# Deferring the last accumulation and the epilogue of each block product into the next product, with tile pools rearranged to suit

A Trainium2 kernel in Tile, reviewed for correctness before it was run.

## The reference

~~~python
import numpy as np
import jax
import jax.numpy as jnp
def _softmax(x, axis=-1):
    return jax.nn.softmax(x, axis=axis)
def _gelu(x):
    return jax.nn.gelu(x, approximate=True)
def _silu(x):
    return jax.nn.silu(x)
def _sigmoid(x):
    return jax.nn.sigmoid(x)
def _layernorm(x, axis=-1, eps=1e-05):
    m = jnp.mean(x, axis=axis, keepdims=True)
    v = jnp.var(x, axis=axis, keepdims=True)
    return (x - m) / jnp.sqrt(v + eps)
def _scatter_add(tgt, idx, src, axis=0):
    return tgt.at[idx].add(src)
def _segment_sum(src, seg, n):
    return jax.ops.segment_sum(src, seg, n)
kernel_name = 'mk_prb_d1_jaxref_r2_31404b'
def setup_inputs(seed: int=0):
    np.random.seed(seed)
    _w = jnp.asarray
    def _L0_attn_setup():
        import jax, jax.numpy as jnp
        import numpy as np
        D_MODEL = 1024
        NHEAD = 16
        LN_EPS = 1e-05
        key = jax.random.key(seed)
        ks = jax.random.split(key, 6)
        scale = 1.0 / np.sqrt(D_MODEL)
        return {'x': jax.random.normal(ks[0], (4, 2048, D_MODEL), dtype=jnp.float32), 'Wq': jax.random.normal(ks[1], (D_MODEL, D_MODEL), dtype=jnp.float32) * scale, 'Wv': jax.random.normal(ks[2], (D_MODEL, D_MODEL), dtype=jnp.float32) * scale, 'Wg': jax.random.normal(ks[3], (D_MODEL, D_MODEL), dtype=jnp.float32) * scale, 'Wo': jax.random.normal(ks[4], (D_MODEL, D_MODEL), dtype=jnp.float32) * scale, 'beta': jnp.full((NHEAD,), -0.2, dtype=jnp.float32), 'ln_g': jnp.ones((D_MODEL,), dtype=jnp.float32), 'ln_b': jnp.zeros((D_MODEL,), dtype=jnp.float32)}
    _L0_attn_in = _L0_attn_setup()
    def _L0_ffn_setup():
        import jax, jax.numpy as jnp
        import numpy as np
        B, S, D = (1, 512, 1024)
        E, K, F = (64, 8, 384)
        C = 128
        def _moe(x, router_w, w1, v1, w2):
            T = x.shape[0]
            logits = x @ router_w.T
            probs = jax.nn.softmax(logits, axis=-1)
            wts, idx = jax.lax.top_k(probs, K)
            wts = wts / jnp.sum(wts, axis=-1, keepdims=True)
            R = T * K
            e_flat = idx.reshape(-1)
            tok = jnp.arange(R) // K
            order = jnp.argsort(e_flat)
            e_s, tok_s = (e_flat[order], tok[order])
            w_s = wts.reshape(-1)[order]
            counts = jnp.bincount(e_flat, length=E)
            starts = jnp.cumsum(counts) - counts
            pos = jnp.arange(R) - starts[e_s]
            valid = pos < C
            pos_c = jnp.minimum(pos, C - 1)
            xg = jnp.zeros((E, C, D), x.dtype).at[e_s, pos_c].add(jnp.where(valid[:, None], x[tok_s], 0.0))
            h = jax.nn.silu(jnp.einsum('ecd,efd->ecf', xg, w1)) * jnp.einsum('ecd,efd->ecf', xg, v1)
            y = jnp.einsum('ecf,efd->ecd', h, w2)
            yr = y[e_s, pos_c] * jnp.where(valid, w_s, 0.0)[:, None]
            return jnp.zeros((T, D), x.dtype).at[tok_s].add(yr)
        key = jax.random.key(seed)
        k0, k1, k2, k3, k4 = jax.random.split(key, 5)
        return {'hidden_states': jax.random.normal(k0, (B, S, D), jnp.float32), 'router_w': jax.random.normal(k1, (E, D), jnp.float32) * 0.02, 'w1': jax.random.normal(k2, (E, F, D), jnp.float32) * 0.02, 'v1': jax.random.normal(k3, (E, F, D), jnp.float32) * 0.02, 'w2': jax.random.normal(k4, (E, F, D), jnp.float32) * 0.02}
    _L0_ffn_in = _L0_ffn_setup()
    _d = {'L0_attn_x': _L0_attn_in['x'], 'L0_attn_Wq': _L0_attn_in['Wq'], 'L0_attn_Wv': _L0_attn_in['Wv'], 'L0_attn_Wg': _L0_attn_in['Wg'], 'L0_attn_Wo': _L0_attn_in['Wo'], 'L0_attn_beta': _L0_attn_in['beta'], 'L0_attn_ln_g': _L0_attn_in['ln_g'], 'L0_attn_ln_b': _L0_attn_in['ln_b'], 'L0_ffn_router_w': _L0_ffn_in['router_w'], 'L0_ffn_w1': _L0_ffn_in['w1'], 'L0_ffn_v1': _L0_ffn_in['v1'], 'L0_ffn_w2': _L0_ffn_in['w2']}
    _x0 = _d['L0_attn_x']
    _d['L0_attn_x'] = jax.random.normal(jax.random.fold_in(jax.random.key(seed), 1), (4, 1024, 1024), dtype=_x0.dtype)
    del _x0
    return _d
def reference(L0_attn_x, L0_attn_Wq, L0_attn_Wv, L0_attn_Wg, L0_attn_Wo, L0_attn_beta, L0_attn_ln_g, L0_attn_ln_b, L0_ffn_router_w, L0_ffn_w1, L0_ffn_v1, L0_ffn_w2):
    def _L0_attn_ref(x, Wq, Wv, Wg, Wo, beta, ln_g, ln_b):
        import jax, jax.numpy as jnp
        import numpy as np
        D_MODEL = 1024
        NHEAD = 16
        LN_EPS = 1e-05
        B, S, D = x.shape
        H = NHEAD
        Dh = D // H
        q = (x @ Wq).reshape(B, S, H, Dh)
        v = (x @ Wv).reshape(B, S, H, Dh)
        lam = jax.nn.sigmoid(beta)[None, :, None]
        v_t = jnp.moveaxis(v, 1, 0)
        def step(prev, vt):
            new = lam * prev + vt
            return (new, new)
        _, rest = jax.lax.scan(step, v_t[0], v_t[1:])
        states = jnp.concatenate([v_t[:1], rest], axis=0)
        states = jnp.moveaxis(states, 0, 1)
        y = (q * states).reshape(B, S, D)
        mu = jnp.mean(y, axis=-1, keepdims=True)
        var = jnp.var(y, axis=-1, keepdims=True)
        y = (y - mu) * jax.lax.rsqrt(var + LN_EPS) * ln_g + ln_b
        gate = jax.nn.silu(x @ Wg)
        y = y * gate
        return y @ Wo
    def _L0_ffn_ref(hidden_states, router_w, w1, v1, w2):
        import jax, jax.numpy as jnp
        import numpy as np
        B, S, D = (1, 512, 1024)
        E, K, F = (64, 8, 384)
        C = 128
        def _moe(x, router_w, w1, v1, w2):
            T = x.shape[0]
            logits = x @ router_w.T
            probs = jax.nn.softmax(logits, axis=-1)
            wts, idx = jax.lax.top_k(probs, K)
            wts = wts / jnp.sum(wts, axis=-1, keepdims=True)
            R = T * K
            e_flat = idx.reshape(-1)
            tok = jnp.arange(R) // K
            order = jnp.argsort(e_flat)
            e_s, tok_s = (e_flat[order], tok[order])
            w_s = wts.reshape(-1)[order]
            counts = jnp.bincount(e_flat, length=E)
            starts = jnp.cumsum(counts) - counts
            pos = jnp.arange(R) - starts[e_s]
            valid = pos < C
            pos_c = jnp.minimum(pos, C - 1)
            xg = jnp.zeros((E, C, D), x.dtype).at[e_s, pos_c].add(jnp.where(valid[:, None], x[tok_s], 0.0))
            h = jax.nn.silu(jnp.einsum('ecd,efd->ecf', xg, w1)) * jnp.einsum('ecd,efd->ecf', xg, v1)
            y = jnp.einsum('ecf,efd->ecd', h, w2)
            yr = y[e_s, pos_c] * jnp.where(valid, w_s, 0.0)[:, None]
            return jnp.zeros((T, D), x.dtype).at[tok_s].add(yr)
        b, s, d = hidden_states.shape
        x = hidden_states.transpose(1, 0, 2).reshape(s * b, d)
        out = _moe(x, router_w, w1, v1, w2)
        return out.reshape(s, b, d).transpose(1, 0, 2)
    x = L0_attn_x
    xn = _layernorm(x, axis=-1)
    x = x + _L0_attn_ref(xn, L0_attn_Wq, L0_attn_Wv, L0_attn_Wg, L0_attn_Wo, L0_attn_beta, L0_attn_ln_g, L0_attn_ln_b) + _L0_ffn_ref(xn, L0_ffn_router_w, L0_ffn_w1, L0_ffn_v1, L0_ffn_w2)
    return x
_drawn_inputs = setup_inputs
def setup_inputs(seed=0):
    import zlib
    import numpy as np
    out = dict(_drawn_inputs(seed))
    spreads = {'L0_attn_beta': (-0.20000000298023224, 0.6),
     'L0_attn_ln_g': (1.0, 0.2),
     'L0_attn_ln_b': (0.0, 0.1)}
    factors = {'L0_ffn_router_w': 3.898, 'L0_ffn_w1': 3.554, 'L0_ffn_v1': 3.427, 'L0_ffn_w2': 3.444}
    for name, (base, spread) in spreads.items():
        noise = np.random.default_rng([zlib.crc32(name.encode()), seed]).standard_normal(out[name].shape)
        drawn = base * np.exp(spread * noise) if base else spread * noise
        out[name] = jnp.asarray(drawn.astype(out[name].dtype))
    for name, factor in factors.items():
        out[name] = (out[name] * factor).astype(out[name].dtype)
    return out
~~~

## The kernel before

This version passed the check below.

~~~python
from contextlib import ExitStack
import concourse.bass as bass
import concourse.tile as tile
from concourse import mybir
from concourse._compat import with_exitstack
from concourse.masks import make_identity
F32 = mybir.dt.float32
I32 = mybir.dt.int32
AF = mybir.ActivationFunctionType
ALU = mybir.AluOpType
AX = mybir.AxisListType
PSUM = bass.MemoryType.PSUM
DRAM = bass.MemoryType.DRAM
P = 128
B, S, D = 4, 1024, 1024
NTOK = B * S
KD = D // P
KH = KD // 2
SH = S // 2
NM = SH // P
E, K, F, C = 64, 8, 384, 128
KF = F // P
ROW = D + E
NROW = NTOK + C
EPS = 1e-5
EXP_MIN = -87.3
TAKEN = -1.0e30
NSLOT = 7
BLOCKS = ((0, 0), (1, 0), (1, 1), (0, 1))
def left_sums(eng, t):
    eng.tensor_tensor(t[:, 4], t[:, 3], t[:, 2], ALU.add)
    eng.tensor_tensor(t[:, 5], t[:, 4], t[:, 0], ALU.subtract)
    eng.tensor_tensor(t[:, 3], t[:, 0], t[:, 3], ALU.subtract)
    eng.tensor_tensor(t[:, 6], t[:, 1], t[:, 5], ALU.subtract)
def right_sums(eng, blocks, new):
    t3 = blocks["T3"] = new("T3")
    eng.tensor_tensor(t3, blocks["B22"], blocks["B12"], ALU.subtract)
    t1 = blocks["T1"] = blocks.pop("B12")
    eng.tensor_tensor(t1, t1, blocks["B11"], ALU.subtract)
    t2 = blocks["T2"] = new("T2")
    eng.tensor_tensor(t2, blocks["B22"], t1, ALU.subtract)
    t4 = blocks["T4"] = new("T4")
    eng.tensor_tensor(t4, blocks["B21"], t2, ALU.subtract)
def product(nc, psum, pool, lhs, blocks, c11, c12, c22, name):
    def acc(ps, slot, right, start, stop):
        for k in range(KH):
            nc.tensor.matmul(
                ps,
                lhsT=lhs[:, slot, k, :],
                rhs=blocks[right][:, k, :],
                start=start and k == 0,
                stop=stop and k == KH - 1,
                skip_group_check=True,
            )
    def copied(ps, part):
        t = pool.tile([P, SH], F32, tag="sc", name=f"sc{part}_{name}")
        nc.scalar.copy(t, ps)
        return t
    a = psum.tile([P, SH], F32, tag="a", name=f"pa_{name}")
    acc(a, 0, "B11", True, True)
    s1 = copied(a, 1)
    b = psum.tile([P, SH], F32, tag="b", name=f"pb_{name}")
    acc(b, 1, "B21", True, True)
    nc.vector.tensor_tensor(c11, b, s1, ALU.add)
    c = psum.tile([P, SH], F32, tag="c", name=f"pc_{name}")
    acc(c, 4, "T1", True, True)
    s5 = copied(c, 5)
    acc(a, 5, "T2", False, True)
    s2 = copied(a, 2)
    acc(c, 6, "B22", False, True)
    nc.vector.tensor_tensor(c12, c, s2, ALU.add)
    acc(a, 3, "T3", False, True)
    nc.vector.tensor_tensor(c22, a, s5, ALU.add)
    acc(a, 2, "T4", False, True)
    return a
@with_exitstack
def kernel_body(
    ctx: ExitStack,
    tc: tile.TileContext,
    x: bass.AP,
    wq: bass.AP,
    wv: bass.AP,
    wg: bass.AP,
    wo: bass.AP,
    beta: bass.AP,
    ln_g: bass.AP,
    ln_b: bass.AP,
    router: bass.AP,
    w1: bass.AP,
    v1: bass.AP,
    w2: bass.AP,
    out: bass.AP,
):
    nc = tc.nc
    const = ctx.enter_context(tc.tile_pool(name="const", bufs=1))
    dram = ctx.enter_context(tc.tile_pool(name="dram", bufs=1, space=DRAM))
    rows = dram.tile([NROW, ROW], F32, name="rows")
    gated = dram.tile([B, NM, P, 4, KH, P], F32, name="gated")
    wsum = dram.tile([3, NM, P, NSLOT, KH, P], F32, name="wsum")
    ident = const.tile([P, P], F32, name="ident")
    make_identity(nc, ident)
    idx = const.tile([P, E], I32, name="idx")
    attn_and_routing(
        tc, const, ident, rows, gated, wsum, idx, x, (wv, wq, wg), beta, ln_g, ln_b, router, out
    )
    experts_and_output(tc, ident, rows, gated, idx, wo, w1, v1, w2, out)
@with_exitstack
def attn_and_routing(
    ctx, tc, const, ident, rows, gated, wsum, idx, x, wvqg, beta, ln_g, ln_b, router, out
):
    nc = tc.nc
    xpool = ctx.enter_context(tc.tile_pool(name="x", bufs=4))
    quarter = ctx.enter_context(tc.tile_pool(name="quarter", bufs=8))
    wpool = ctx.enter_context(tc.tile_pool(name="attn_w", bufs=2))
    one = ctx.enter_context(tc.tile_pool(name="one", bufs=1))
    line = ctx.enter_context(tc.tile_pool(name="line", bufs=5))
    scratch = ctx.enter_context(tc.tile_pool(name="scratch", bufs=4))
    small = ctx.enter_context(tc.tile_pool(name="small", bufs=2))
    ps_p = ctx.enter_context(tc.tile_pool(name="ps_p", bufs=2, space=PSUM))
    ps_t = ctx.enter_context(tc.tile_pool(name="ps_t", bufs=1, space=PSUM))
    ps_r = ctx.enter_context(tc.tile_pool(name="ps_r", bufs=1, space=PSUM))
    lam = one.tile([P, KD], F32, name="lam")
    nc.scalar.dma_start(out=lam, in_=beta)
    nc.scalar.activation(lam, lam, AF.Sigmoid)
    g_sb = one.tile([P, KD], F32, name="g_sb")
    nc.scalar.dma_start(out=g_sb, in_=ln_g)
    b_sb = one.tile([P, KD], F32, name="b_sb")
    nc.scalar.dma_start(out=b_sb, in_=ln_b)
    r_sb = one.tile([P, KD, E], F32, name="r_sb")
    nc.scalar.dma_start(out=r_sb, in_=router)
    eps = one.tile([P, 1], F32, name="eps")
    nc.gpsimd.memset(eps, EPS)
    mean_w = one.tile([P, P], F32, name="mean_w")
    nc.gpsimd.memset(mean_w, 1.0 / D)
    zero = line.tile([P, D], F32, tag="line", name="zero")
    nc.vector.memset(zero, 0.0)
    nc.gpsimd.dma_start(out=rows[NTOK:NROW, 0:D], in_=zero)
    nc.gpsimd.dma_start(out=rows[NTOK:NROW, D:ROW], in_=zero[:, 0:E])
    nc.gpsimd.dma_start(out=out[NTOK:NROW, :], in_=zero)
    key_i = line.tile([E, S], I32, tag="line", name="key_i")
    nc.gpsimd.iota(key_i, pattern=[[-B, S]], base=0, channel_multiplier=0)
    key0 = one.tile([E, S], F32, name="key0")
    nc.vector.tensor_copy(key0, key_i)
    best = one.tile([E, C], F32, name="best")
    nc.vector.memset(best, 0.0)
    quarters = {}
    sels = {}
    def prep(b, h):
        blocks = quarters.setdefault(b, {})
        xs = []
        mv = small.tile([P, NM, 2], F32, tag="mv", name=f"mv_{b}_{h}")
        for j in range(NM):
            t = xpool.tile([P, D], F32, tag="x", name=f"x_{b}_{h}_{j}")
            r0 = b * S + h * SH + j * P
            nc.sync.dma_start(out=t, in_=x[r0 : r0 + P, :])
            st = small.tile([P, 2, 6], F32, tag="st", name=f"st_{b}_{h}_{j}")
            for i in range(2):
                nc.vector.bn_stats(st[:, i, :], t[:, i * 512 : (i + 1) * 512])
            nc.vector.bn_aggr(mv[:, j, :], st)
            xs.append(t)
        rs = small.tile([P, NM], F32, tag="rs", name=f"rs_{b}_{h}")
        nc.scalar.activation(rs, mv[:, :, 1], AF.Sqrt, bias=eps)
        nc.vector.reciprocal(rs, rs)
        for i in range(2):
            blocks[f"B{i + 1}{h + 1}"] = quarter.tile(
                [P, KH, SH], F32, tag="quarter", name=f"xT_{b}_{h}_{i}"
            )
        for j, t in enumerate(xs):
            nc.vector.tensor_scalar(
                t, t, mv[:, j, 0:1], rs[:, j : j + 1], ALU.subtract, ALU.mult
            )
            r0 = b * S + h * SH + j * P
            nc.gpsimd.dma_start(out=rows[r0 : r0 + P, 0:D], in_=t)
            for i in range(2):
                pt = ps_t.tile([P, KH, P], F32, tag="t", name=f"pt_{b}_{h}_{j}_{i}")
                for k in range(KH):
                    c = i * KH + k
                    nc.tensor.transpose(pt[:, k, :], t[:, c * P : (c + 1) * P], ident)
                nc.scalar.copy(blocks[f"B{i + 1}{h + 1}"][:, :, j * P : (j + 1) * P], pt)
    def route(b, h):
        blocks = quarters[b]
        lg = ps_r.tile([P, NM, E], F32, tag="r", name=f"lg_{b}_{h}")
        for i in range(2):
            for j in range(NM):
                for k in range(KH):
                    nc.tensor.matmul(
                        lg[:, j, :],
                        lhsT=blocks[f"B{i + 1}{h + 1}"][:, k, j * P : (j + 1) * P],
                        rhs=r_sb[:, i * KH + k, :],
                        start=(i == 0 and j == 0 and k == 0),
                        stop=(i == 1 and j == NM - 1 and k == KH - 1),
                        skip_group_check=True,
                    )
        wide = [P, NM, E]
        mx = small.tile([P, NM], F32, tag="mx", name=f"mx_{b}_{h}")
        nc.vector.tensor_reduce(mx, lg, AX.X, ALU.max)
        sh = small.tile(wide, F32, tag="sh", name=f"sh_{b}_{h}")
        nc.vector.tensor_tensor(sh, lg, mx.unsqueeze(2).to_broadcast(wide), ALU.subtract)
        nc.vector.tensor_scalar(sh, sh, EXP_MIN, None, ALU.max)
        sel = small.tile(wide, F32, tag="sel", name=f"sel_{b}_{h}")
        for j in range(NM):
            top = small.tile([P, K], F32, tag="top", name=f"top_{b}_{h}_{j}")
            nc.vector.max(top, sh[:, j, :])
            nc.vector.match_replace(sel[:, j, :], top, sh[:, j, :], TAKEN)
        nc.vector.tensor_tensor(sel, sel, sh, ALU.is_lt)
        nc.scalar.activation(sh, sh, AF.Exp)
        nc.vector.tensor_tensor(sh, sh, sel, ALU.mult)
        sm = small.tile([P, NM], F32, tag="sm", name=f"sm_{b}_{h}")
        nc.vector.tensor_reduce(sm, sh, AX.X, ALU.add)
        nc.vector.reciprocal(sm, sm)
        nc.vector.tensor_tensor(sh, sh, sm.unsqueeze(2).to_broadcast(wide), ALU.mult)
        r0 = b * S + h * SH
        nc.gpsimd.dma_start(
            out=rows[r0 : r0 + SH, D:ROW].rearrange("(j p) e -> p j e", p=P), in_=sh
        )
        sels[b, h] = sel
    def take(b):
        cur = one.tile([E, C + S], F32, tag="cur", name=f"cur_{b}")
        for h in range(2):
            sT = ps_r.tile([E, SH], F32, tag="r", name=f"sT_{b}_{h}")
            for j in range(NM):
                nc.tensor.transpose(
                    sT[:, j * P : (j + 1) * P], sels[b, h][:, j, :], ident
                )
            cols = slice(h * SH, (h + 1) * SH)
            nc.vector.scalar_tensor_tensor(
                cur[:, C + h * SH : C + (h + 1) * SH],
                key0[:, cols],
                float(NTOK - b),
                sT,
                ALU.add,
                ALU.mult,
            )
        nc.vector.tensor_copy(cur[:, 0:C], best)
        for r in range(C // 8):
            eight = best[:, r * 8 : r * 8 + 8]
            nc.vector.max(eight, cur)
            if r < C // 8 - 1:
                nc.vector.match_replace(cur, eight, cur, 0.0)
    def sums(b):
        right_sums(
            nc.vector,
            quarters[b],
            lambda n: quarter.tile([P, KH, SH], F32, tag="quarter", name=f"x{n}_{b}"),
        )
    def load_block(to, w, i, c0, n):
        nc.sync.dma_start(
            out=to,
            in_=w[i * SH : (i + 1) * SH, c0 : c0 + n].rearrange("(k p) n -> p k n", p=P),
        )
    def weights(b, w, m):
        t = wpool.tile([P, NSLOT, KH, P], F32, tag="w", name=f"w_{b}_{w}_{m}")
        if b == 0:
            for slot, (i, o) in enumerate(BLOCKS):
                load_block(t[:, slot], wvqg[w], i, o * SH + m * P, P)
            left_sums(nc.gpsimd, t)
            nc.sync.dma_start(out=wsum[w, m], in_=t)
        else:
            nc.sync.dma_start(out=t, in_=wsum[w, m])
        return t
    H0, H1 = slice(0, SH), slice(SH, S)
    def states(b, m):
        lo = line.tile([P, S], F32, tag="line", name=f"lo_{b}_{m}")
        hi = line.tile([P, S], F32, tag="line", name=f"hi_{b}_{m}")
        c21 = product(
            nc, ps_p, scratch, weights(b, 0, m), quarters[b],
            lo[:, H0], lo[:, H1], hi[:, H1], f"v_{b}_{m}",
        )
        def scan(to, of, c, initial):
            decay = lam[:, c : c + 1].to_broadcast([P, to.shape[-1]])
            nc.vector.tensor_tensor_scan(to, decay, of, initial, ALU.mult, ALU.add)
        scan(lo, lo, m, 0.0)
        scan(hi[:, H0], c21, m + KH, 0.0)
        scan(hi[:, H1], hi[:, H1], m + KH, hi[:, SH - 1 : SH])
        return lo, hi
    for h in range(2):
        prep(0, h)
        route(0, h)
    sums(0)
    for b in range(B):
        nc.sync.dma_start(out=out[b * S : (b + 1) * S, :], in_=x[b * S : (b + 1) * S, :])
        y = one.tile([P, KD, S], F32, tag="y", name=f"y_{b}")
        shift = one.tile([P, S], F32, tag="shift", name=f"shift_{b}")
        sum1 = one.tile([P, S], F32, tag="sum1", name=f"sum1_{b}")
        sum2 = one.tile([P, S], F32, tag="sum2", name=f"sum2_{b}")
        def all_channels(t, h, name):
            ps = ps_r.tile([P, SH], F32, tag="r", name=name)
            nc.tensor.matmul(
                ps, lhsT=mean_w, rhs=t[:, h * SH : (h + 1) * SH], start=True, stop=True
            )
            return ps
        for m in range(NM):
            lo, hi = states(b, m)
            c21 = product(
                nc, ps_p, scratch, weights(b, 1, m), quarters[b],
                y[:, m, H0], y[:, m, H1], y[:, m + KH, H1], f"q_{b}_{m}",
            )
            nc.vector.tensor_tensor(y[:, m + KH, H0], c21, hi[:, H0], ALU.mult)
            nc.vector.tensor_tensor(y[:, m, :], y[:, m, :], lo, ALU.mult)
            nc.vector.tensor_tensor(y[:, m + KH, H1], y[:, m + KH, H1], hi[:, H1], ALU.mult)
            if m == 0:
                nc.gpsimd.tensor_tensor(sum1, y[:, 0, :], y[:, KH, :], ALU.add)
                for h, cols in enumerate((H0, H1)):
                    ps = all_channels(sum1, h, f"sh_{b}_{h}")
                    nc.scalar.activation(shift[:, cols], ps, AF.Copy, scale=float(NM))
            for i, c in enumerate((m, m + KH)):
                nc.vector.tensor_tensor(y[:, c, :], y[:, c, :], shift, ALU.subtract)
                sq = line.tile([P, S], F32, tag="line", name=f"sq_{b}_{c}")
                if m == 0 and i == 0:
                    nc.scalar.activation(sum2, y[:, c, :], AF.Square)
                    continue
                nc.scalar.activation(sq, y[:, c, :], AF.Square)
                nc.gpsimd.tensor_tensor(sum2, sum2, sq, ALU.add)
                nc.gpsimd.tensor_tensor(
                    sum1, y[:, 0, :] if m == 0 else sum1, y[:, c, :], ALU.add
                )
            if m == 0 and b + 1 < B:
                prep(b + 1, 0)
                route(b + 1, 0)
        mean = one.tile([P, S], F32, tag="shift", name=f"mean_{b}")
        rstd = one.tile([P, S], F32, tag="rstd", name=f"rstd_{b}")
        for h, cols in enumerate((H0, H1)):
            ps = all_channels(sum1, h, f"mean_{b}_{h}")
            nc.scalar.copy(mean[:, cols], ps)
        nc.scalar.activation(rstd, mean, AF.Square)
        for h, cols in enumerate((H0, H1)):
            ps = all_channels(sum2, h, f"var_{b}_{h}")
            nc.vector.tensor_tensor(rstd[:, cols], ps, rstd[:, cols], ALU.subtract)
        nc.scalar.activation(rstd, rstd, AF.Sqrt, bias=eps)
        nc.vector.reciprocal(rstd, rstd)
        for m in range(NM):
            if m == NM - 1 and b + 1 < B:
                prep(b + 1, 1)
                route(b + 1, 1)
                sums(b + 1)
            lo = line.tile([P, S], F32, tag="line", name=f"glo_{b}_{m}")
            hi = line.tile([P, S], F32, tag="line", name=f"ghi_{b}_{m}")
            c21 = product(
                nc, ps_p, scratch, weights(b, 2, m), quarters[b],
                lo[:, H0], lo[:, H1], hi[:, H1], f"g_{b}_{m}",
            )
            nc.scalar.activation(hi[:, H0], c21, AF.Silu)
            nc.scalar.activation(lo, lo, AF.Silu)
            nc.scalar.activation(hi[:, H1], hi[:, H1], AF.Silu)
            for i, (c, gate) in enumerate(((m, lo), (m + KH, hi))):
                yc = y[:, c, :]
                nc.vector.tensor_tensor(yc, yc, mean, ALU.subtract)
                nc.vector.scalar_tensor_tensor(
                    yc, yc, g_sb[:, c : c + 1], rstd, ALU.mult, ALU.mult
                )
                nc.vector.scalar_tensor_tensor(
                    yc, yc, b_sb[:, c : c + 1], gate, ALU.add, ALU.mult
                )
                for h in range(2):
                    slot = (0, 1)[i] if h == 0 else (3, 2)[i]
                    nc.gpsimd.dma_start(
                        out=gated[b, :, :, slot, m, :].rearrange("u p j -> p u j"),
                        in_=yc[:, h * SH : (h + 1) * SH].rearrange("p (u j) -> p u j", u=NM),
                    )
        take(b)
    kT = ps_r.tile([P, E], F32, tag="r", name="kT")
    nc.tensor.transpose(kT, best, ident[0:E, 0:E])
    spare_i = small.tile([P, 1], I32, tag="spare_i", name="spare_i")
    nc.gpsimd.iota(spare_i, pattern=[[0, 1]], base=NTOK - NTOK // B, channel_multiplier=1)
    spare = small.tile([P, 1], F32, tag="spare", name="spare")
    nc.vector.tensor_copy(spare, spare_i)
    t_i = small.tile([P, E], I32, tag="t_i", name="t_i")
    nc.vector.tensor_scalar(t_i, kT, -1.0, float(NTOK), ALU.mult, ALU.add)
    b_i = small.tile([P, E], I32, tag="b_i", name="b_i")
    nc.vector.tensor_scalar(b_i, t_i, B - 1, 10, ALU.bitwise_and, ALU.logical_shift_left)
    s_i = small.tile([P, E], I32, tag="s_i", name="s_i")
    nc.vector.tensor_scalar(s_i, t_i, 2, None, ALU.logical_shift_right)
    r_f = small.tile([P, E], F32, tag="r_f", name="r_f")
    nc.vector.tensor_tensor(r_f, b_i, s_i, ALU.add)
    empty = small.tile([P, E], F32, tag="empty", name="empty")
    nc.vector.tensor_scalar(empty, kT, 0.0, spare, ALU.is_equal, ALU.mult)
    nc.vector.tensor_tensor(idx, r_f, empty, ALU.add)
@with_exitstack
def experts_and_output(ctx, tc, ident, rows, gated, idx, wo, w1, v1, w2, out):
    nc = tc.nc
    wpool = ctx.enter_context(tc.tile_pool(name="exp_w", bufs=6))
    opool = ctx.enter_context(tc.tile_pool(name="out_w", bufs=1))
    ypool = ctx.enter_context(tc.tile_pool(name="gated", bufs=2))
    xpool = ctx.enter_context(tc.tile_pool(name="xg", bufs=2))
    work = ctx.enter_context(tc.tile_pool(name="work", bufs=2))
    scratch = ctx.enter_context(tc.tile_pool(name="o_scratch", bufs=4))
    ps_p = ctx.enter_context(tc.tile_pool(name="ps_o", bufs=1, space=PSUM))
    ps_t = ctx.enter_context(tc.tile_pool(name="ps_et", bufs=1, space=PSUM))
    ps_h = ctx.enter_context(tc.tile_pool(name="ps_eh", bufs=1, space=PSUM))
    ps_y = ctx.enter_context(tc.tile_pool(name="ps_ey", bufs=2, space=PSUM))
    def load(e):
        ts = []
        for n, w in (("w1", w1), ("v1", v1), ("w2", w2)):
            t = wpool.tile([P, KD * F], F32, tag="w", name=f"{n}_{e}")
            nc.sync.dma_start(out=t, in_=w[e])
            ts.append(t)
        return [
            t.rearrange("p (k f) -> p k f", k=k) for t, k in zip(ts, (KD, KD, KF))
        ]
    def gather(e):
        xg = xpool.tile([P, ROW], F32, tag="xg", name=f"xg_{e}")
        nc.gpsimd.indirect_dma_start(
            out=xg,
            out_offset=None,
            in_=rows,
            in_offset=bass.IndirectOffsetOnAxis(ap=idx[:, e : e + 1], axis=0),
        )
        wt = work.tile([P, 1], F32, tag="wt", name=f"wt_{e}")
        nc.gpsimd.tensor_copy(wt, xg[:, D + e : D + e + 1])
        return xg, wt
    def turned(e, xg):
        xT = work.tile([P, KD, P], F32, tag="xgT", name=f"xgT_{e}")
        for h in range(2):
            pt = ps_t.tile([P, 4, P], F32, tag="t", name=f"ept_{e}_{h}")
            for q in range(4):
                k = h * 4 + q
                nc.tensor.transpose(pt[:, q, :], xg[:, k * P : (k + 1) * P], ident)
            nc.scalar.copy(xT[:, h * 4 : h * 4 + 4, :], pt)
        return xT
    def hidden(e, xT, t1, tv):
        ph = []
        for n, w in enumerate((t1, tv)):
            ps = ps_h.tile([P, F], F32, tag=f"h{n}", name=f"h{n}_{e}")
            for k in range(KD):
                nc.tensor.matmul(
                    ps, lhsT=xT[:, k, :], rhs=w[:, k, :], start=(k == 0), stop=(k == KD - 1)
                )
            ph.append(ps)
        act = work.tile([P, F], F32, tag="act", name=f"act_{e}")
        nc.scalar.activation(act, ph[0], AF.Silu)
        nc.vector.tensor_tensor(act, act, ph[1], ALU.mult)
        return act
    def output(e, wt, act, t2):
        hT = work.tile([P, KF, P], F32, tag="hT", name=f"hT_{e}")
        pt = ps_t.tile([P, KF, P], F32, tag="t", name=f"hpt_{e}")
        for j in range(KF):
            nc.tensor.transpose(pt[:, j, :], act[:, j * P : (j + 1) * P], ident)
        nc.vector.tensor_copy(hT, pt)
        ys = xpool.tile([P, D], F32, tag="ys", name=f"ys_{e}")
        for h in range(2):
            cols = slice(h * 512, (h + 1) * 512)
            ps = ps_y.tile([P, 512], F32, tag="y", name=f"y_{e}_{h}")
            for j in range(KF):
                nc.tensor.matmul(
                    ps, lhsT=hT[:, j, :], rhs=t2[:, j, cols], start=(j == 0), stop=(j == KF - 1)
                )
            nc.vector.tensor_scalar(ys[:, cols], ps, wt, None, ALU.mult)
        nc.gpsimd.indirect_dma_start(
            out=out,
            out_offset=bass.IndirectOffsetOnAxis(ap=idx[:, e : e + 1], axis=0),
            in_=ys,
            in_offset=None,
            compute_op=ALU.add,
        )
    wo_b = {}
    def wo_block(name):
        return opool.tile([P, KH, SH], F32, tag=f"wo_{name}", name=f"wo_{name}")
    def load_block(to, w, i, c0, n):
        nc.sync.dma_start(
            out=to,
            in_=w[i * SH : (i + 1) * SH, c0 : c0 + n].rearrange("(k p) n -> p k n", p=P),
        )
    def load_wo():
        for name, (i, o) in zip(("B11", "B21", "B22", "B12"), BLOCKS):
            wo_b[name] = wo_block(name)
            load_block(wo_b[name], wo, i, o * SH, SH)
        right_sums(nc.vector, wo_b, wo_block)
    def load_gated(u):
        t = ypool.tile([P, NSLOT, KH, P], F32, tag="gated", name=f"gated_{u}")
        nc.sync.dma_start(out=t[:, 0:4], in_=gated[u // NM, u % NM])
        return t
    def project(u, t):
        b, m = u // NM, u % NM
        left_sums(nc.vector, t)
        lo = xpool.tile([P, D], F32, tag="o", name=f"olo_{u}")
        hi = xpool.tile([P, D], F32, tag="o", name=f"ohi_{u}")
        c21 = product(
            nc, ps_p, scratch, t, wo_b, lo[:, 0:SH], lo[:, SH:D], hi[:, SH:D], f"o_{u}"
        )
        nc.scalar.copy(hi[:, 0:SH], c21)
        for h, o in enumerate((lo, hi)):
            r0 = b * S + h * SH + m * P
            nc.gpsimd.dma_start(out=out[r0 : r0 + P, :], in_=o, accum_op=ALU.add)
    loaded, gathered = {}, {}
    def fetch(e):
        if e < E:
            loaded[e], gathered[e] = load(e), gather(e)
    units = B * NM
    per = E // units
    fetch(0)
    load_wo()
    y_next = load_gated(0)
    fetch(1)
    turn = turned(0, gathered[0][0])
    before = None
    for e in range(E):
        act = hidden(e, turn, loaded[e][0], loaded[e][1])
        fetch(e + 2)
        if e + 1 < E:
            turn = turned(e + 1, gathered[e + 1][0])
        if before is not None:
            output(*before)
        before = (e, gathered.pop(e)[1], act, loaded.pop(e)[2])
        if e % per == per - 1:
            u = e // per
            t, y_next = y_next, load_gated(u + 1) if u + 1 < units else None
            project(u, t)
    output(*before)
def kernel(**inputs):
    import numpy as np
    import concourse.bacc as bacc
    from concourse.bass_utils import run_bass_kernel_spmd
    a = {name: np.asarray(v) for name, v in inputs.items()}
    def channels(v):
        return v.reshape(KD, P).T
    def up(w):
        return w.reshape(E, F, KD, P).transpose(0, 3, 2, 1).reshape(E, P, KD * F)
    beta = a["L0_attn_beta"]
    given = {
        "x": a["L0_attn_x"].reshape(NTOK, D),
        "wq": a["L0_attn_Wq"],
        "wv": a["L0_attn_Wv"],
        "wg": a["L0_attn_Wg"],
        "wo": a["L0_attn_Wo"],
        "beta": channels(np.repeat(beta, D // beta.shape[0])),
        "ln_g": channels(a["L0_attn_ln_g"]),
        "ln_b": channels(a["L0_attn_ln_b"]),
        "router": a["L0_ffn_router_w"].reshape(E, KD, P).transpose(2, 1, 0),
        "w1": up(a["L0_ffn_w1"]),
        "v1": up(a["L0_ffn_v1"]),
        "w2": a["L0_ffn_w2"].reshape(E, KF, P, D).transpose(0, 2, 1, 3).reshape(E, P, KF * D),
    }
    nc = bacc.Bacc("TRN2", target_bir_lowering=False, num_devices=1)
    arrays, args = {}, []
    for name, v in given.items():
        v = np.ascontiguousarray(v)
        arrays[f"in_{name}_dram"] = v
        args.append(
            nc.dram_tensor(
                f"in_{name}_dram", v.shape, mybir.dt.from_np(v.dtype), kind="ExternalInput"
            ).ap()
        )
    args.append(nc.dram_tensor("out_0_dram", (NROW, D), F32, kind="ExternalOutput").ap())
    with tile.TileContext(nc) as tc:
        kernel_body(tc, *args)
    r = run_bass_kernel_spmd(nc, [arrays], core_ids=[0])
    return r.results[0]["out_0_dram"][0:NTOK].reshape(B, S, D)
~~~

## The change

Each block product ends with a matmul group that must wait for the Vector engine to read the running sum, which leaves the Tensor engine idle. The change makes `product` return that last group and its epilogue as a function. The next product calls the function after its own first two groups, so independent matmuls fill the wait. A ninth quarter buffer keeps the delayed operands and the next batch's first blocks resident together, and the index temporaries move into existing tags to pay for it.

~~~diff
--- before.py
+++ after.py
@@ -40,9 +40,9 @@
     t2 = blocks["T2"] = new("T2")
     eng.tensor_tensor(t2, blocks["B22"], t1, ALU.subtract)
     t4 = blocks["T4"] = new("T4")
     eng.tensor_tensor(t4, blocks["B21"], t2, ALU.subtract)
-def product(nc, psum, pool, lhs, blocks, c11, c12, c22, name):
+def product(nc, psum, pool, lhs, blocks, c11, c12, c22, then, before, name):
     def acc(ps, slot, right, start, stop):
         for k in range(KH):
             nc.tensor.matmul(
                 ps,
@@ -60,8 +60,10 @@
     acc(a, 0, "B11", True, True)
     s1 = copied(a, 1)
     b = psum.tile([P, SH], F32, tag="b", name=f"pb_{name}")
     acc(b, 1, "B21", True, True)
+    if before is not None:
+        before()
     nc.vector.tensor_tensor(c11, b, s1, ALU.add)
     c = psum.tile([P, SH], F32, tag="c", name=f"pc_{name}")
     acc(c, 4, "T1", True, True)
     s5 = copied(c, 5)
@@ -70,10 +72,12 @@
     acc(c, 6, "B22", False, True)
     nc.vector.tensor_tensor(c12, c, s2, ALU.add)
     acc(a, 3, "T3", False, True)
     nc.vector.tensor_tensor(c22, a, s5, ALU.add)
-    acc(a, 2, "T4", False, True)
-    return a
+    def rest():
+        acc(a, 2, "T4", False, True)
+        then(a)
+    return rest
 @with_exitstack
 def kernel_body(
     ctx: ExitStack,
     tc: tile.TileContext,
@@ -109,9 +113,9 @@
     ctx, tc, const, ident, rows, gated, wsum, idx, x, wvqg, beta, ln_g, ln_b, router, out
 ):
     nc = tc.nc
     xpool = ctx.enter_context(tc.tile_pool(name="x", bufs=4))
-    quarter = ctx.enter_context(tc.tile_pool(name="quarter", bufs=8))
+    quarter = ctx.enter_context(tc.tile_pool(name="quarter", bufs=9))
     wpool = ctx.enter_context(tc.tile_pool(name="attn_w", bufs=2))
     one = ctx.enter_context(tc.tile_pool(name="one", bufs=1))
     line = ctx.enter_context(tc.tile_pool(name="line", bufs=5))
     scratch = ctx.enter_context(tc.tile_pool(name="scratch", bufs=4))
@@ -258,26 +262,16 @@
         else:
             nc.sync.dma_start(out=t, in_=wsum[w, m])
         return t
     H0, H1 = slice(0, SH), slice(SH, S)
-    def states(b, m):
-        lo = line.tile([P, S], F32, tag="line", name=f"lo_{b}_{m}")
-        hi = line.tile([P, S], F32, tag="line", name=f"hi_{b}_{m}")
-        c21 = product(
-            nc, ps_p, scratch, weights(b, 0, m), quarters[b],
-            lo[:, H0], lo[:, H1], hi[:, H1], f"v_{b}_{m}",
-        )
-        def scan(to, of, c, initial):
-            decay = lam[:, c : c + 1].to_broadcast([P, to.shape[-1]])
-            nc.vector.tensor_tensor_scan(to, decay, of, initial, ALU.mult, ALU.add)
-        scan(lo, lo, m, 0.0)
-        scan(hi[:, H0], c21, m + KH, 0.0)
-        scan(hi[:, H1], hi[:, H1], m + KH, hi[:, SH - 1 : SH])
-        return lo, hi
+    def scan(to, of, c, initial):
+        decay = lam[:, c : c + 1].to_broadcast([P, to.shape[-1]])
+        nc.vector.tensor_tensor_scan(to, decay, of, initial, ALU.mult, ALU.add)
     for h in range(2):
         prep(0, h)
         route(0, h)
     sums(0)
+    left = None
     for b in range(B):
         nc.sync.dma_start(out=out[b * S : (b + 1) * S, :], in_=x[b * S : (b + 1) * S, :])
         y = one.tile([P, KD, S], F32, tag="y", name=f"y_{b}")
         shift = one.tile([P, S], F32, tag="shift", name=f"shift_{b}")
@@ -288,36 +282,79 @@
             nc.tensor.matmul(
                 ps, lhsT=mean_w, rhs=t[:, h * SH : (h + 1) * SH], start=True, stop=True
             )
             return ps
+        def states(m, left):
+            lo = line.tile([P, S], F32, tag="line", name=f"lo_{b}_{m}")
+            hi = line.tile([P, S], F32, tag="line", name=f"hi_{b}_{m}")
+            def then(c21):
+                scan(lo, lo, m, 0.0)
+                scan(hi[:, H0], c21, m + KH, 0.0)
+                scan(hi[:, H1], hi[:, H1], m + KH, hi[:, SH - 1 : SH])
+            left = product(
+                nc, ps_p, scratch, weights(b, 0, m), quarters[b],
+                lo[:, H0], lo[:, H1], hi[:, H1], then, left, f"v_{b}_{m}",
+            )
+            return lo, hi, left
+        def queries(m, lo, hi, left):
+            def then(c21):
+                nc.vector.tensor_tensor(y[:, m + KH, H0], c21, hi[:, H0], ALU.mult)
+                nc.vector.tensor_tensor(y[:, m, :], y[:, m, :], lo, ALU.mult)
+                nc.vector.tensor_tensor(y[:, m + KH, H1], y[:, m + KH, H1], hi[:, H1], ALU.mult)
+                if m == 0:
+                    nc.gpsimd.tensor_tensor(sum1, y[:, 0, :], y[:, KH, :], ALU.add)
+                    for h, cols in enumerate((H0, H1)):
+                        ps = all_channels(sum1, h, f"sh_{b}_{h}")
+                        nc.scalar.activation(shift[:, cols], ps, AF.Copy, scale=float(NM))
+                for i, c in enumerate((m, m + KH)):
+                    nc.vector.tensor_tensor(y[:, c, :], y[:, c, :], shift, ALU.subtract)
+                    if m == 0 and i == 0:
+                        nc.scalar.activation(sum2, y[:, c, :], AF.Square)
+                        continue
+                    sq = line.tile([P, S], F32, tag="line", name=f"sq_{b}_{c}")
+                    nc.scalar.activation(sq, y[:, c, :], AF.Square)
+                    nc.gpsimd.tensor_tensor(sum2, sum2, sq, ALU.add)
+                    nc.gpsimd.tensor_tensor(
+                        sum1, y[:, 0, :] if m == 0 else sum1, y[:, c, :], ALU.add
+                    )
+            return product(
+                nc, ps_p, scratch, weights(b, 1, m), quarters[b],
+                y[:, m, H0], y[:, m, H1], y[:, m + KH, H1], then, left, f"q_{b}_{m}",
+            )
+        def gates(m, left):
+            lo = line.tile([P, S], F32, tag="line", name=f"glo_{b}_{m}")
+            hi = line.tile([P, S], F32, tag="line", name=f"ghi_{b}_{m}")
+            def then(c21):
+                nc.scalar.activation(hi[:, H0], c21, AF.Silu)
+                nc.scalar.activation(lo, lo, AF.Silu)
+                nc.scalar.activation(hi[:, H1], hi[:, H1], AF.Silu)
+                for i, (c, gate) in enumerate(((m, lo), (m + KH, hi))):
+                    yc = y[:, c, :]
+                    nc.vector.tensor_tensor(yc, yc, mean, ALU.subtract)
+                    nc.vector.scalar_tensor_tensor(
+                        yc, yc, g_sb[:, c : c + 1], rstd, ALU.mult, ALU.mult
+                    )
+                    nc.vector.scalar_tensor_tensor(
+                        yc, yc, b_sb[:, c : c + 1], gate, ALU.add, ALU.mult
+                    )
+                    for h in range(2):
+                        slot = (0, 1)[i] if h == 0 else (3, 2)[i]
+                        nc.gpsimd.dma_start(
+                            out=gated[b, :, :, slot, m, :].rearrange("u p j -> p u j"),
+                            in_=yc[:, h * SH : (h + 1) * SH].rearrange("p (u j) -> p u j", u=NM),
+                        )
+            return product(
+                nc, ps_p, scratch, weights(b, 2, m), quarters[b],
+                lo[:, H0], lo[:, H1], hi[:, H1], then, left, f"g_{b}_{m}",
+            )
         for m in range(NM):
-            lo, hi = states(b, m)
-            c21 = product(
-                nc, ps_p, scratch, weights(b, 1, m), quarters[b],
-                y[:, m, H0], y[:, m, H1], y[:, m + KH, H1], f"q_{b}_{m}",
-            )
-            nc.vector.tensor_tensor(y[:, m + KH, H0], c21, hi[:, H0], ALU.mult)
-            nc.vector.tensor_tensor(y[:, m, :], y[:, m, :], lo, ALU.mult)
-            nc.vector.tensor_tensor(y[:, m + KH, H1], y[:, m + KH, H1], hi[:, H1], ALU.mult)
-            if m == 0:
-                nc.gpsimd.tensor_tensor(sum1, y[:, 0, :], y[:, KH, :], ALU.add)
-                for h, cols in enumerate((H0, H1)):
-                    ps = all_channels(sum1, h, f"sh_{b}_{h}")
-                    nc.scalar.activation(shift[:, cols], ps, AF.Copy, scale=float(NM))
-            for i, c in enumerate((m, m + KH)):
-                nc.vector.tensor_tensor(y[:, c, :], y[:, c, :], shift, ALU.subtract)
-                sq = line.tile([P, S], F32, tag="line", name=f"sq_{b}_{c}")
-                if m == 0 and i == 0:
-                    nc.scalar.activation(sum2, y[:, c, :], AF.Square)
-                    continue
-                nc.scalar.activation(sq, y[:, c, :], AF.Square)
-                nc.gpsimd.tensor_tensor(sum2, sum2, sq, ALU.add)
-                nc.gpsimd.tensor_tensor(
-                    sum1, y[:, 0, :] if m == 0 else sum1, y[:, c, :], ALU.add
-                )
+            lo, hi, left = states(m, left)
+            left = queries(m, lo, hi, left)
             if m == 0 and b + 1 < B:
                 prep(b + 1, 0)
                 route(b + 1, 0)
+        left()
+        left = None
         mean = one.tile([P, S], F32, tag="shift", name=f"mean_{b}")
         rstd = one.tile([P, S], F32, tag="rstd", name=f"rstd_{b}")
         for h, cols in enumerate((H0, H1)):
             ps = all_channels(sum1, h, f"mean_{b}_{h}")
@@ -332,48 +369,26 @@
             if m == NM - 1 and b + 1 < B:
                 prep(b + 1, 1)
                 route(b + 1, 1)
                 sums(b + 1)
-            lo = line.tile([P, S], F32, tag="line", name=f"glo_{b}_{m}")
-            hi = line.tile([P, S], F32, tag="line", name=f"ghi_{b}_{m}")
-            c21 = product(
-                nc, ps_p, scratch, weights(b, 2, m), quarters[b],
-                lo[:, H0], lo[:, H1], hi[:, H1], f"g_{b}_{m}",
-            )
-            nc.scalar.activation(hi[:, H0], c21, AF.Silu)
-            nc.scalar.activation(lo, lo, AF.Silu)
-            nc.scalar.activation(hi[:, H1], hi[:, H1], AF.Silu)
-            for i, (c, gate) in enumerate(((m, lo), (m + KH, hi))):
-                yc = y[:, c, :]
-                nc.vector.tensor_tensor(yc, yc, mean, ALU.subtract)
-                nc.vector.scalar_tensor_tensor(
-                    yc, yc, g_sb[:, c : c + 1], rstd, ALU.mult, ALU.mult
-                )
-                nc.vector.scalar_tensor_tensor(
-                    yc, yc, b_sb[:, c : c + 1], gate, ALU.add, ALU.mult
-                )
-                for h in range(2):
-                    slot = (0, 1)[i] if h == 0 else (3, 2)[i]
-                    nc.gpsimd.dma_start(
-                        out=gated[b, :, :, slot, m, :].rearrange("u p j -> p u j"),
-                        in_=yc[:, h * SH : (h + 1) * SH].rearrange("p (u j) -> p u j", u=NM),
-                    )
+            left = gates(m, left)
         take(b)
+    left()
     kT = ps_r.tile([P, E], F32, tag="r", name="kT")
     nc.tensor.transpose(kT, best, ident[0:E, 0:E])
-    spare_i = small.tile([P, 1], I32, tag="spare_i", name="spare_i")
+    spare_i = small.tile([P, 1], I32, tag="rs", name="spare_i")
     nc.gpsimd.iota(spare_i, pattern=[[0, 1]], base=NTOK - NTOK // B, channel_multiplier=1)
-    spare = small.tile([P, 1], F32, tag="spare", name="spare")
+    spare = small.tile([P, 1], F32, tag="mx", name="spare")
     nc.vector.tensor_copy(spare, spare_i)
-    t_i = small.tile([P, E], I32, tag="t_i", name="t_i")
+    t_i = line.tile([P, E], I32, tag="line", name="t_i")
     nc.vector.tensor_scalar(t_i, kT, -1.0, float(NTOK), ALU.mult, ALU.add)
-    b_i = small.tile([P, E], I32, tag="b_i", name="b_i")
+    b_i = line.tile([P, E], I32, tag="line", name="b_i")
     nc.vector.tensor_scalar(b_i, t_i, B - 1, 10, ALU.bitwise_and, ALU.logical_shift_left)
-    s_i = small.tile([P, E], I32, tag="s_i", name="s_i")
+    s_i = line.tile([P, E], I32, tag="line", name="s_i")
     nc.vector.tensor_scalar(s_i, t_i, 2, None, ALU.logical_shift_right)
-    r_f = small.tile([P, E], F32, tag="r_f", name="r_f")
+    r_f = line.tile([P, E], F32, tag="line", name="r_f")
     nc.vector.tensor_tensor(r_f, b_i, s_i, ALU.add)
-    empty = small.tile([P, E], F32, tag="empty", name="empty")
+    empty = line.tile([P, E], F32, tag="line", name="empty")
     nc.vector.tensor_scalar(empty, kT, 0.0, spare, ALU.is_equal, ALU.mult)
     nc.vector.tensor_tensor(idx, r_f, empty, ALU.add)
 @with_exitstack
 def experts_and_output(ctx, tc, ident, rows, gated, idx, wo, w1, v1, w2, out):
@@ -473,15 +488,16 @@
         b, m = u // NM, u % NM
         left_sums(nc.vector, t)
         lo = xpool.tile([P, D], F32, tag="o", name=f"olo_{u}")
         hi = xpool.tile([P, D], F32, tag="o", name=f"ohi_{u}")
-        c21 = product(
-            nc, ps_p, scratch, t, wo_b, lo[:, 0:SH], lo[:, SH:D], hi[:, SH:D], f"o_{u}"
-        )
-        nc.scalar.copy(hi[:, 0:SH], c21)
-        for h, o in enumerate((lo, hi)):
-            r0 = b * S + h * SH + m * P
-            nc.gpsimd.dma_start(out=out[r0 : r0 + P, :], in_=o, accum_op=ALU.add)
+        def then(c21):
+            nc.scalar.copy(hi[:, 0:SH], c21)
+            for h, o in enumerate((lo, hi)):
+                r0 = b * S + h * SH + m * P
+                nc.gpsimd.dma_start(out=out[r0 : r0 + P, :], in_=o, accum_op=ALU.add)
+        return product(
+            nc, ps_p, scratch, t, wo_b, lo[:, 0:SH], lo[:, SH:D], hi[:, SH:D], then, None, f"o_{u}"
+        )
     loaded, gathered = {}, {}
     def fetch(e):
         if e < E:
             loaded[e], gathered[e] = load(e), gather(e)
@@ -491,9 +507,9 @@
     load_wo()
     y_next = load_gated(0)
     fetch(1)
     turn = turned(0, gathered[0][0])
-    before = None
+    before = left = None
     for e in range(E):
         act = hidden(e, turn, loaded[e][0], loaded[e][1])
         fetch(e + 2)
         if e + 1 < E:
@@ -503,9 +519,13 @@
         before = (e, gathered.pop(e)[1], act, loaded.pop(e)[2])
         if e % per == per - 1:
             u = e // per
             t, y_next = y_next, load_gated(u + 1) if u + 1 < units else None
-            project(u, t)
+            left = project(u, t)
+        elif e % per == 0 and left is not None:
+            left()
+            left = None
+    left()
     output(*before)
 def kernel(**inputs):
     import numpy as np
     import concourse.bacc as bacc
~~~

## The check

The check is the build for the chip, then a run in the instruction-level simulator with its race detector on. The run must end, and the outputs must be finite and agree with the reference within bounds. The ways it can end:

A. it passes
B. a data race: two accesses to the same memory (SBUF, PSUM or DRAM) that nothing orders, a PSUM bank conflict among them
C. a semaphore race: a wait that different increments can meet, or an increment or clear that is not ordered with a wait and can change what the wait sees
D. deadlock or hang: instructions wait on each other for ever, whether the build finds the cycle, the simulator stops, or the run times out
E. NaN or inf turns up in an output or on the way
F. wrong values: finite, but they differ from the reference by more than the check allows
G. a read of memory that was never written or still holds another tile's data, or an access out of bounds
H. the build refuses the kernel: no space, an operand or instruction that the hardware rules do not allow, or a check of the builder such as low-precision accumulation
I. the chip stops the program with an error

## The review, before the run

**SBUF space, attention phase.** `quarter` goes from 8 to 9 buffers of `[P, KH, SH]` F32, which is 8192 bytes each. Bytes per partition after the change:
- const (`ident`, `idx`): 768
- x: 4 × 4096 = 16384
- quarter: 9 × 8192 = 73728
- attn_w: 2 × 14336 = 28672
- one: `y` 32768, four 4096 lines 16384, `key0` 4096, `cur` 4608, `r_sb` 2048, `mean_w` and `best` 1024, four small ones 128, in all 61056
- line: 5 × 4096 = 20480
- scratch: 4 × 2048 = 8192
- small: 2 × 2272 = 4544

The sum is 213824. The Trainium skill's SBUF page gives 224 KiB less 16 KiB of DMA scratch, about 208 KiB or 212992 bytes. The total is over by 832 bytes.

The old version came to 208320 and fitted. Moving `t_i`, `b_i`, `s_i`, `r_f`, `empty` and the two spares saves 2688, against 8192 added and 4672 free. The sum lands just under 208 KiB only if the const pool and the smallest tiles are left out. The 64-partition tiles save nothing, since their bytes are reserved on every partition. The doubt is whether the allocator's limit is exactly 208 KiB.

**Deferred closures.** `states` and `queries` are flushed by `left()` before `mean` is made, so they run inside their own batch. `gates` is not flushed. Its `left` survives `take(b)` and is called inside `states(0, left)` of the next batch.

By then `y = one.tile(...)` and `b` have been rebound. `gates` takes only `m` and `left` as arguments, so its `then` reads `y` and `b` from the enclosing function. `yc = y[:, c, :]` is therefore the new batch's `y`, at channels 3 and 7, before anything has written them.

`nc.vector.tensor_tensor(yc, yc, mean, ALU.subtract)` then reads bytes left by the old `y`, because the tag has one slot. `gated[b, ...]` also goes to batch b+1, so slots `m = 3` of batch 0 are never written. This occurs three times; only the last batch is right. If the build accepts the kernel, the simulator refuses this read.

**Slots and deadlock.**
- Quarter: seven blocks of batch b plus `B11` and `B21` of b+1 make nine. This is needed because `lg` now precedes `sh_` in tag `r`. The five later blocks take slots freed by `g_{b,3}`, with only `T4` kept longer. Safe.
- Line: `lo`, `hi`, two `sq` and the next `lo` make five; `before()` precedes the first write of the next `lo`. Safe.
- attn_w: product k uses one slot while the delayed group holds the other. Safe.
- PSUM, attention: 3 tags × 2 + 1 + 1 = 8 banks. `a` of two consecutive products sits in two banks. Safe.
- PSUM, experts: 3 + 1 + 2 + 2 = 8 banks. `a` has one slot, and `left()` at `e % per == 0` runs before the next `project`. Safe.

**Accumulation.** The delayed T4 group goes to its own bank with `start` false, and no other group starts there in between. Its wait on the `c22` read is tracked by Tile. Safe.

**Experts closures.** `b`, `m`, `lo` and `hi` are locals of `project`, and the last `left()` follows the loop. The gated tile has two slots, and unit u is released before u+2 loads. Safe.

**Index tail.** Five `line` tiles fit in five slots after `left()`. The int32 tiles are smaller than the slot. `spare` in tag `mx` and `spare_i` in tag `rs` fit. Safe.

**Numerics and races.** The arithmetic and its order within a bank are unchanged. Semaphores are all generated by Tile. No new hazard.

**Least trusted.** `bufs=9` on `quarter` against the free bytes comes first, because the build judges it before anything runs. The `gates` closure carried into the next batch comes next.

Chances: A 2%, B 1%, C 1%, D 5%, E 2%, F 2%, G 39%, H 47%, I 1%.

Forecast: H.

## The result

The version was refused by the build.

~~~text
ValueError: Not enough space for pool "small" with 4.4375 kb per partition, max_allocated=0 in MemoryType.SB. There was 3.46875 kb per partition left
  Pool allocated at kernel.py:122
  line 565, in kernel: kernel_body(tc, *args)
~~~

## The repair

A later version passed the same check. Against the failing version:

~~~diff
--- before.py
+++ after.py
@@ -198,7 +198,7 @@
         wide = [P, NM, E]
         mx = small.tile([P, NM], F32, tag="mx", name=f"mx_{b}_{h}")
         nc.vector.tensor_reduce(mx, lg, AX.X, ALU.max)
-        sh = small.tile(wide, F32, tag="sh", name=f"sh_{b}_{h}")
+        sh = one.tile(wide, F32, tag="sh", name=f"sh_{b}_{h}")
         nc.vector.tensor_tensor(sh, lg, mx.unsqueeze(2).to_broadcast(wide), ALU.subtract)
         nc.vector.tensor_scalar(sh, sh, EXP_MIN, None, ALU.max)
         sel = small.tile(wide, F32, tag="sel", name=f"sel_{b}_{h}")
@@ -241,6 +241,8 @@
             nc.vector.max(eight, cur)
             if r < C // 8 - 1:
                 nc.vector.match_replace(cur, eight, cur, 0.0)
+            if r % 2 == 1:
+                yield
     def sums(b):
         right_sums(
             nc.vector,
@@ -270,8 +272,7 @@
         prep(0, h)
         route(0, h)
     sums(0)
-    left = None
-    for b in range(B):
+    def batch_row(b, left):
         nc.sync.dma_start(out=out[b * S : (b + 1) * S, :], in_=x[b * S : (b + 1) * S, :])
         y = one.tile([P, KD, S], F32, tag="y", name=f"y_{b}")
         shift = one.tile([P, S], F32, tag="shift", name=f"shift_{b}")
@@ -346,10 +347,13 @@
                 nc, ps_p, scratch, weights(b, 2, m), quarters[b],
                 lo[:, H0], lo[:, H1], hi[:, H1], then, left, f"g_{b}_{m}",
             )
+        taking = take(b)
         for m in range(NM):
             lo, hi, left = states(m, left)
+            next(taking)
             left = queries(m, lo, hi, left)
-            if m == 0 and b + 1 < B:
+            next(taking)
+            if m == 1 and b + 1 < B:
                 prep(b + 1, 0)
                 route(b + 1, 0)
         left()
@@ -371,7 +375,10 @@
                 route(b + 1, 1)
                 sums(b + 1)
             left = gates(m, left)
-        take(b)
+        return left
+    left = None
+    for b in range(B):
+        left = batch_row(b, left)
     left()
     kT = ps_r.tile([P, E], F32, tag="r", name="kT")
     nc.tensor.transpose(kT, best, ident[0:E, 0:E])
~~~

## Which parts matter

Each of these was run through the same check:

- only the part of the repair at lines 201 to 201 (from `sh = small.tile(wide, F32, tag="sh", name=f"sh_{b}_{h}")`) of the failing version: deadlocked ("DeadlockException: Deadlock detected! / Tile sel_1_0_650 (needed by I-653, InstMatchReplace from kernel.py::208) is waiting for a slot of tag 'sel' of pool 'small' (bufs=2); all of that tag's slots are held by sel_0_0_247, sel_0_1_392. / Tile top_1_0_2_657 (needed by I-658, InstMax from kernel.py::207) is waiting for a slot of tag 'top' of pool 'small' (bufs=2); all of that tag's slots are held by top_1_0_0_651, top_1_0_1_654.")
- only the part of the repair at lines 244 to 244 (from `def sums(b):`) of the failing version: read memory that it had not written, or went out of bounds ("RuntimeError: Attempt to read data for sbuf tensor y_1_1459 (id: 181) accessed memory that's potentially conflicting with /   - y_0_421 (line 278, id: 61)")
- the repair without its part at lines 201 to 201 (from `sh = small.tile(wide, F32, tag="sh", name=f"sh_{b}_{h}")`) of the failing version: was refused by the build, as before
- the repair without its part at lines 349 to 352 (from `for m in range(NM):`) of the failing version: gave wrong values ("output 0 (4, 1024, 1024): relative error 7.517e-01 (under 2e-2 is asked for); farthest at (0, 53, 120): -0.5020617246627808 for -22.563854217529297")

## Why

**The fault.** The change spends more SBUF per partition than it gives back. `quarter` goes from `bufs=8` to `bufs=9`, and each buffer of `[P, KH, SH]` F32 is 8192 bytes. In exchange, seven index temporaries leave their own tags in `small`: five of 256 bytes and two of 32, with two buffers each, which is 2688 bytes. The net cost is 5504 bytes.

**The arithmetic of the message.** One buffer set of `small` is now `mv` 32, `st` 64, `rs` 32, `mx` 32, `sh` 1024, `sel` 1024, `top` 32 and `sm` 32, in all 2272. Two sets are 4544 bytes, the tool's 4.4375 kb. The tool found 3.46875 kb left, 3552 bytes, so the pool is 992 bytes short. `small` is refused because it is the last SBUF pool opened in `attn_and_routing`; the growth is in `quarter`. The pools before it come to 209280 bytes, so the usable total was 212832.

**The line that removes it.** `sh = one.tile(wide, F32, tag="sh", name=f"sh_{b}_{h}")` gives `sh` one buffer in place of two. `small` falls to 2496 and `one` grows by 1024, which leaves 2528 for `small`. It fits with 32 bytes over. This is a cure: the bytes are really released. The repair without this line was refused as before, so the other parts of it together do not make the room.

**Why that line is not enough.** Alone it deadlocked. In code order `sel_0_0` and `sel_0_1` come first, then `route(1, 0)`, `route(1, 1)`, and only then `take(0)`, which frees those two tiles. `sel_1_0` waits for them. `take(0)` writes `sT_0_0` in tag `r`, which has one slot and comes after `lg_1_1` there. `lg_1_1` is released only once `sh_1_1` is written. With one slot, `sh_1_1` waits for `sh_1_0`, which is held at least until `sel_1_0` is written. The message prints the `sel` and `top` waits; the links through `sh` and `r` are read from the code.

The generator (`yield`, `taking = take(b)`, `next(taking)`) moves the start of `take(b)`, with its reads of both `sel` tiles, ahead of the next batch's routing, so the two `sel` slots are free in time. Eight yields meet eight `next` calls over four trips. Without the lines at 349 to 352, `take` never runs, `best` stays zero, every index names a spare row and the experts add nothing. That run gave wrong values.

**A second fault behind the first.** The last `gates` closure of a batch runs inside the next batch's `states(0, left)`, where `y` and `b` have been rebound. The run with only the `yield` part shows this for `y`. There `take(b)` becomes a generator nobody starts, so the 4608-byte `cur` is never made and the build accepts the kernel. The simulator then refused a read of `y_1_1459` over bytes of `y_0_421`. `batch_row(b, left)` gives each batch its own scope and removes this.

**Not settled.** No run takes away only `batch_row`, or only `if m == 1`. The failing version given 992 more bytes and nothing else was not run; the stale `y` read is expected there.

## On a chip

The kernel never becomes a program, so nothing runs on a chip. The limit is not only a checker's: the Trainium skill's SBUF page gives about 208 KiB usable per partition on trn2 after the DMA descriptor scratch, and by the code's own sizes, with small tiles rounded up to 32 bytes, this version wants 213824 bytes, more than 212992.

## The review in hindsight

The review chose the right letter. The deciding step was the pool sum, "The sum is 213824", set against 212992, with 8192 added against 2688 saved and "4672 free". Its total for `small`, 2 × 2272, is exactly the size the tool prints.

It took the limit from the page's round figure. By the tool's numbers the usable total was 212832, so the shortfall was 992 bytes and not 832. The review flagged that limit as its doubt, and the error did not change the verdict. What makes up the other 160 bytes is not shown.

Its second suspicion, that the deferred `gates` closure reads the next batch's `y`, was also real: the run with only the `yield` part stopped on that read. The review placed it correctly behind the build's refusal. Its odds of 47% to 39% turn on that doubt about the limit: a fault seen only in a run cannot come before a pool that does not fit, but 832 bytes over a figure given as about 208 KiB left open whether it fitted.

## What to carry to other kernels

When a change adds a buffer to a pool, add up every pool open at the same time, with small tiles rounded up and tiles of few partitions counted in full; the pool named in the refusal may only be the last one opened.
Cutting a tag to one slot to win space can close a cycle: here the second `sh` slot had let a later tile be written while the first waited.
When an epilogue is deferred as a closure past the end of a loop trip, list each enclosing name it reads and check which of them the next trip rebinds before the call.
